# A change to a kernel

A Trainium2 kernel in raw Bass for eight cores. Each change is traced through the code before it is run; then its result is given, and at the end why.

## The inputs

From the reference program:

~~~python
kernel_name = 'mk_adaln_attn_ffn_d1_seqx_r4_9bdb05'
~~~

The reference program's inputs, by name, type and shape, before any split over the cores:

~~~text
x: float32 [4, 512, 512]
cond_2048: float32 [4, 512]
L0_cond_W_ih: float32 [512, 1536]
L0_cond_W_hh: float32 [512, 1536]
L0_cond_b_ih: float32 [1536]
L0_cond_b_hh: float32 [1536]
L0_attn_w_q_a: float32 [512, 384]
L0_attn_q_a_ln: float32 [384]
L0_attn_w_q_b: float32 [384, 3072]
L0_attn_w_kv_a: float32 [512, 192]
L0_attn_kv_a_ln: float32 [128]
L0_attn_w_kv_b: float32 [128, 4096]
L0_attn_w_out: float32 [2048, 512]
L0_cond2_rms_weight: float32 [512]
L0_cond2_Wk: float32 [512, 512]
L0_cond2_Wo: float32 [512, 512]
L0_cond2_ln_gamma: float32 [512]
L0_cond2_ln_beta: float32 [512]
L0_ffn_W_up: float32 [2048, 512]
L0_ffn_W_gate: float32 [2048, 512]
L0_ffn_W_down: float32 [512, 2048]
~~~

## The kernel

This version passes the check below. Parts that the changes do not touch are left out, as marked.

~~~python
from contextlib import ExitStack
import concourse.bass as bass
import numpy as np
from concourse import mybir
F32 = mybir.dt.float32
F16 = mybir.dt.float16
BF16 = mybir.dt.bfloat16
ACT = mybir.ActivationFunctionType
ALU = mybir.AluOpType
AX_X = mybir.AxisListType.X
NCORES = 8
P = 128
B, T, D = 4, 512, 512
HALVES = NCORES // B
C = D // P
NT = T // P
NH = 16
QL, KL = 384, 128
DN, DR, DV = 128, 64, 128
QC = QL // P
F = 2048
# ... lines 22 to 25 left out
QSCALE = float(1.0 / np.sqrt(DN + DR))
RMS_EPS = 1e-6
TERN_EPS = 1e-8
UP = 64.0
# ... lines 30 to 32 left out
GATES = 3
GC = GATES * C
TW = 512
NPIECE = 3 * C * F // TW
HALF_P = P // 2
WIDTHS = (P, HALF_P)
TILES = [(0, P)] + [(start, HALF_P) for start in range(P, T, HALF_P)]
UNITS = [(q, tuple(range(h, h + P // width))) for q, (_, width) in enumerate(TILES) for h in range(0, NH, P // width)]
NU = len(UNITS)
FIRST = [next(g for g, unit in enumerate(UNITS) if unit[0] == q) for q in range(len(TILES))]
FIRST_UNIT = {P: 13, HALF_P: 12}
LATENT = {P: dict(q=(1, 2, 3), kv=(4, 5), keep_q=3, keep_kv=5, squares=(4, 6), keys=7, sums=(7, 8), mean=8, diagonal=9,
                  spread=11, scale=11, parts=12, rows=13),
# ... lines 46 to 48 left out
PHASES = {P: dict(project_rope=1, project=1, copy_q=1, rotate=2, scores_latent=6, scores_rope=6, row_max=6, exponent=7,
                  normalise=7, turn_probs=9, copy_probs=9, values=11, copy_o=11, output=14),
          HALF_P: dict(project_rope=1, project=1, copy_q=1, rotate=1, scores_latent=4, scores_rope=5, row_max=5,
                       exponent=6, normalise=6, turn_probs=8, copy_probs=8, values=12, copy_o=12, output=15)}
SPLIT_PHASES = dict(low_q=2, low_probs=9)
SPLIT = len(TILES) - 2
# ... lines 55 to 63 stand in the diff
def flat(x):
    return x.rearrange("p a b -> p (a b)")
def rope_leads(g):
    return len(UNITS[g][1]) > 1 or UNITS[g][1][0] % 2 == 0
def ropes_until(g):
    return sum(rope_leads(i) for i in range(g + 1))
def background():
    parts = {}
    at = 0
    for g, (q, _) in enumerate(UNITS[:FIRST[-1]]):
# ... lines 74 to 77 left out
        phases = {**PHASES[pace], **(SPLIT_PHASES if before_last else AT_END[pace].get(FIRST[q + 1] - g, {}))}
# ... lines 79 to 87 left out
def key_chunks(q):
    end = sum(TILES[q])
    return [(k, min(P, end - k * P)) for k in range((end + P - 1) // P)]
def build(nc, a):
    tern_scratch = nc.dram_tensor("tern_scratch", [3, P, C * F], F16, kind="Internal").ap()
    with ExitStack() as ctx:
        def sem(name):
            return ctx.enter_context(nc.semaphore(name))
        def sb(stack, name, shape, dt=F32):
            return stack.enter_context(nc.sbuf_tensor(name, shape, dt))
        bank = [ctx.enter_context(nc.psum_tensor(f"bank{i}", [P, 512], F32)) for i in range(8)]
        ident = sb(ctx, "ident", [P, P])
# ... lines 100 to 102 left out
        x1_t = sb(ctx, "x1_t", [P, C, T])
# ... lines 104 to 110 left out
        ld_tern = [sem(f"ld_tern_{w}") for w in ("up", "gate", "down")]
        with ExitStack() as st:
            recurrence_and_attention(nc, a, tern_scratch, sem, lambda *r: sb(st, *r), bank, ident, ones, minus_half,
                                     x1_t, block_parts, w_scale, late, tern, ld_tern, mix_w, small, ld_small)
        with ExitStack() as st:
            mixing_and_expert(nc, a, sem, lambda *r: sb(st, *r), bank, ident, ones, minus_half, x1_t, block_parts, w_scale,
                              tern, ld_tern, mix_w, small, ld_small)
def recurrence_and_attention(nc, a, tern_scratch, sem, sb, bank, ident, ones, minus_half, x1_t, block_parts, w_scale, late,
# ... lines 119 to 127 stand in the diff
    wqk_mem = sb("wqk_mem", [P, NH * QL])
    wqk = wqk_mem[:].bitcast(F16).rearrange("p (h s n) -> p h s n", h=NH, s=2)
    w_raw = wqk_mem[:].rearrange("p (c n) -> p c n", c=C)
    wvo_mem = sb("wvo_mem", [P, NH * D])
    wvo = wvo_mem[:].bitcast(F16).rearrange("p (h s n) -> p h s n", h=NH, s=2)
    w_ih = wvo_mem[:, 0:3 * C * D].rearrange("p (c n) -> p c n", c=C)
    gate_in = late[:, 2 * half_cols:].rearrange("p (m t) -> p m t", m=GC)
# ... lines 135 to 142 left out
    fold_in = sb("fold_in", [P, 2, QL + KL + DV + D])
    fold_flat = flat(fold_in[:])
    prob, prob_t = (fold_flat[:, i * 2 * T:(i + 1) * 2 * T].rearrange("p (s n) -> p s n", s=2) for i in range(2))
# ... lines 146 to 159 left out
    w_qa = sb("w_qa", [P, 2, C, QL], F16)
    w_kva = sb("w_kva", [P, 2, C, 2 * P], F16)
    qa_raw = wvo_mem[:, 3 * C * D:3 * C * D + C * QL].rearrange("p (c n) -> p c n", c=C)
    kva_raw = wqk_mem[:, 12 * QL:12 * QL + C * 2 * P].rearrange("p (c n) -> p c n", c=C)
    rope = sb("rope", [P, T])
    rope_q = sb("rope_q", [P, 2, T])
    dup = sb("dup", [P, P])
    ident_bf = sb("ident_bf", [P, P], BF16)
    causal = sb("causal", [P, sum(WIDTHS)], BF16)
    ln_q = sb("ln_q", [P, QC])
    ln_kv = sb("ln_kv", [P, 1])
# ... lines 171 to 177 left out
    q_t = sb("q_t", [P, 2, P])
    q_rot = sb("q_rot", [P, 2, P])
    split_q = flat(q_t[:]).bitcast(F16).rearrange("p (i s n) -> p i s n", i=2, s=2)
    split_prob = flat(prob_t).bitcast(F16).rearrange("p (i s n) -> p i s n", i=2, s=2)
    split_kv = raw[:, 0].bitcast(F16).rearrange("p (s n) -> p s n", s=2)
    split_rows = raw[:, 1].bitcast(F16).rearrange("p (s k n) -> p s k n", s=2, k=NT)
    negmax = sb("negmax", [P, 2])
# ... lines 185 to 207 stand in the diff
    ld_mix, mix_high, mix_out = sem("ld_mix"), sem("mix_high"), sem("mix_out")
    blocks_summed, blocks_high = sem("blocks_summed"), sem("blocks_high")
# ... lines 210 to 214 left out
    keys_high, keys_low, q_low, probs_low = sem("keys_high"), sem("keys_low"), sem("q_low"), sem("probs_low")
# ... lines 216 to 220 left out
    h_done, h_low, h_put, h_kept = sem("h_done"), sem("h_low"), sem("h_put"), sem("h_kept")
# ... lines 222 to 228 left out
    tr_mm, pt_done, pv_mm, o_done, y_mm, x1_done = (sem("tr_mm"), sem("pt_done"), sem("pv_mm"), sem("o_done"),
                                                    sem("y_mm"), sem("x1_done"))
    GI_STEP = 2
# ... lines 232 to 238 stand in the diff
    LIMITS_SET = 3
    START = {start + width: q for q, (start, width) in enumerate(TILES[:-1])}
    def latent_at(t):
        for end, q in START.items():
            phases = LATENT[TILES[q][1]]
# ... lines 244 to 247 left out
    def vector_has_work(t):
        if any(name in ("low_q", "low_probs", "copy_o", "normalise", "row_max", "rotate", "add_attention", "sum_blocks")
               for name, _ in parts_at.get(t, ())):
            return True
        head, k = divmod(t - FOLD_STEP, FOLD_PACE)
        if 0 <= head < NH and (k != 1 or head % 2 == 0):
# ... lines 254 to 260 stand in the diff
        return sum(TERN_AT[2 * i + 2] < t for i in range(NPIECE))
    gi_cells = gate_in[:, 0:2 * C]
    turn_cells = turn[:].rearrange("p g k s -> p (g k) s")
# ... lines 264 to 271 stand in the diff
            sp.dma_start(x_t[:, :, 0:P], a["x_t"][:, :, 0:P]).then_inc(ld_x[0], 16)
            def load_whh(c):
                sp.dma_start(w_raw[:, c], a["w_hh"][:, c]).then_inc(ld_whh[c], 16)
            def load_wih(c):
# ... lines 276 to 305 stand in the diff
                        sp.wait_ge(mix_out, 4 * C)
                    if pair >= 2:
                        sp.wait_ge(rope_out, pair - 1)
                    sp.dma_start(w_rope_in[:, pair % 2], a["w_rope"][:, pair]).then_inc(ld_rope[pair % 2], 16)
            for name, dst in small.items():
                sp.dma_start(dst[:], a[name]).then_inc(ld_small, 16)
            sp.wait_ge(tern_stored, 16 * NPIECE)
            sp.wait_ge(r_and_s, 2 * T)
            sp.wait_ge(n_put, T)
            sp.wait_ge(rz_put, T)
            for w in range(3):
                sp.dma_start(tern[w], tern_scratch[w]).then_inc(ld_tern[w], 16)
        @block.tensor
# ... lines 319 to 324 stand in the diff
                    mm = pe.matmul((rope_bank, s_bank)[i % 2][:, 0:P], w_ih[:, c, m * P:m * P + P],
                                   x_t[:, c, tile * P:tile * P + P], start=(c == 0), stop=(c == C - 1))
                if part == 1:
                    mm.then_inc(gi_mm, 1)
            def fold_qk(head):
                pe.wait_ge(ld_fold[head % 2], head // 2 * 16 + 16)
                if head == 0:
                    pe.wait_ge(gi_first, 2)
                else:
                    pe.wait_ge(qk_out, head)
                for m in range(QC):
                    mm = pe.matmul(q_bank[:, m * P:m * P + P], fold_in[:, head % 2, m * P:m * P + P],
# ... lines 337 to 342 stand in the diff
                    pe.wait_ge(vo_out, head)
                cols = slice(half * D // 2, half * D // 2 + D // 2)
                mm = pe.matmul(rope_bank[:, cols], fold_in[:, head % 2, QL + KL:QL + KL + DV],
                               fold_in[:, head % 2, QL + KL + DV:][:, cols], start=True, stop=True)
# ... lines 347 to 430 left out
            def value_rows(q):
# ... lines 432 to 437 left out
                first, end = start // P * P, start + width
                pe.transpose(turn_bank[0:end - first, 0:P], kv_t[:, first:end], ident[:]).then_inc(kvr_mm, 1)
            def project_rope(g):
                q, heads = UNITS[g]
                width = TILES[q][1]
                if g == FIRST[q]:
                    pe.wait_ge(krot_done, q + 1)
                    pe.wait_ge(qlat_parts, q + 1)
                    if q == 0:
                        pe.wait_ge(rope_out, NH // 2)
                else:
                    pe.wait_ge(rot_done, g)
                for i in range(max(len(heads) // 2, 1)):
                    for m in range(QC):
                        for n, (w, part) in enumerate(PRODUCTS):
                            mm = pe.matmul(rope_bank[:, i * width:i * width + width],
                                           w_rope[:, heads[0] // 2 + i, w, m * P:m * P + P], q_parts[:, part, m, 0:width],
                                           start=(m == 0 and n == 0), stop=(m == QC - 1 and n == 2))
                mm.then_inc(rope_mm, 1)
# ... lines 457 to 470 stand in the diff
            def scores_latent(g):
                q, _ = UNITS[g]
                start, width = TILES[q]
                end = start + width
                if q >= SPLIT:
                    pe.wait_ge(q_low, g - SPLIT_UNIT + 1)
                    if g == FIRST[q]:
                        pe.wait_ge(keys_low, 2 * (q - SPLIT) + 3)
# ... lines 479 to 491 left out
            def scores_rope(g):
                q, _ = UNITS[g]
                start, width = TILES[q]
                end, mask = start + width, sum(w for w in WIDTHS if w > width)
# ... lines 496 to 500 left out
            def turn_probs(g):
                q, _ = UNITS[g]
                pe.wait_ge(norm_done, g + 1)
                if g == FIRST[q]:
                    if q >= SPLIT:
                        pe.wait_ge(keys_low, 2 * (q - SPLIT) + 4)
                    else:
# ... lines 508 to 519 stand in the diff
                if q >= SPLIT:
                    pe.wait_ge(probs_low, g - SPLIT_UNIT + 1)
                else:
                    pe.wait_ge(pt_done, g + 1)
                if g == FIRST[q]:
                    pe.wait_ge(lat_done, 4 * q + 4)
                else:
                    pe.wait_ge(o_done, g)
# ... lines 528 to 533 stand in the diff
                                           stop=(k == len(chunks) - 1 and n == 2))
                    mm.then_inc(pv_mm, 1)
                    return
                for k, rows in chunks:
                    mm = pe.matmul(o_bank[:, 0:P], kv_rows[0:rows, k, :], prob_t[0:rows, g % 2, k * P:k * P + P],
                                   start=(k == 0), stop=(k == len(chunks) - 1))
                mm.then_inc(pv_mm, 1)
            def output(g):
                q, heads = UNITS[g]
                width = TILES[q][1]
                pe.wait_ge(o_done, g + 1)
                if g == FIRST[q] and q > 0:
                    pe.wait_ge(x1_done, q)
                for i, head in enumerate(heads):
                    for c in range(C):
                        for n, (w, part) in enumerate(PRODUCTS):
                            mm = pe.matmul(y_bank[:, c * width:c * width + width], wvo[:, head, w, c * P:c * P + P],
                                           o_parts[:, g % 2, part, i * width:i * width + width],
                                           start=(head == 0 and c == 0 and n == 0),
                                           stop=(head == NH - 1 and c == C - 1 and n == 2), skip_group_check=True)
                mm.then_inc(y_mm, 1)
# ... lines 555 to 601 left out
            busy = set(range(GI_STEP, GI_STEP + N_GI))
            busy.update(FOLD_STEP + FOLD_PACE * head + k for head in range(NH) for k in range(3))
            for at, parts in parts_at.items():
# ... lines 605 to 624 stand in the diff
                between(t)
                if t not in busy:
                    if t > 0:
                        pe.wait_ge(turned, 3 * t)
                    stay_warm(rz_bank[0:1, 2 * P:4 * P], w_high[:, 0, 0:2 * P], WARM)
                step(t)
            last = len(TILES) - 1
# ... lines 632 to 673 stand in the diff
        def _(act):
            def split_high(c):
                act.wait_ge(ld_whh[c], 16)
                act.activation(w_high[:, c], w_raw[:, c], ACT.Copy).then_inc(w_split[0], 1)
            def split_low(c):
                act.wait_ge(w_split[1], c + 1)
                act.activation(w_low[:, c], w_raw[:, c], ACT.Copy, scale=LOW).then_inc(w_split[2], 1)
            def keep_gate_input(i):
                tile, m = divmod(i, GC)
                act.wait_ge(gi_mm, GATES + i - GC + 1)
                act.activation(gate_in[:, m, tile * P:tile * P + P], (rope_bank, s_bank)[i % 2][:, 0:P], ACT.Identity,
                               scale=UP * (2 if m >= 2 * C else 1), bias=in_bias[:, m:m + 1]).then_inc(gi_kept, 1)
            def step(t):
# ... lines 687 to 691 left out
                act.activation(h_arg[:, :, 1:4:2], n_sum[:, :, 5].unsqueeze(2).to_broadcast([P, C, 2]), ACT.Tanh,
                               scale=0.5 / UP).then_inc(n_gate, 1)
                if t + 1 < T:
                    put_rz(t + 1)
            def keep_state(t):
                act.wait_ge(h_done, 2 * t + 3)
                if t + 1 < T:
                    act.activation(h_arg[:, :, 0:3:2], h_full[:, :, 4].unsqueeze(2).to_broadcast([P, C, 2]), ACT.Copy,
                                   scale=1.0 / UP).then_inc(h_put, 1)
                    put_n(t + 1)
                act.wait_ge(h_low, t + 2)
# ... lines 703 to 708 stand in the diff
            def abs_sums(i):
                act.wait_ge(ld_raw[i % 2], i // 2 * 16 + 16)
                act.activation(abs_out[:], raw[:, i % 2], ACT.Abs,
                               accum_out=abs_part[:, i // (NPIECE // 3), i % (NPIECE // 3):i % (NPIECE // 3) + 1]
# ... lines 713 to 719 stand in the diff
                    act.activation(w_kva[:, 0, c], kva_raw[:, c], ACT.Copy, scale=UP).then_inc(lat_w_high, 1)
            def squares(q, i):
# ... lines 722 to 732 left out
            def keep_value_rows(q):
                rows = key_chunks(q)[-1][1]
                act.wait_ge(kvr_mm, q + 1)
                if q > 0:
                    act.wait_ge(pv_mm, FIRST[q])
# ... lines 738 to 743 left out
            def copy_q(g):
                act.wait_ge(proj_mm, g + 1)
# ... lines 746 to 752 stand in the diff
                act.wait_ge(max_done, g + 1)
                if g >= 2:
# ... lines 755 to 757 left out
            def keys_before(i):
                act.wait_ge(tern_done, 2 * NPIECE)
                act.wait_ge((lat_done, kvr_done)[i], (4 * SPLIT, SPLIT)[i])
                if i == 0:
                    act.activation(split_kv[:, 0, 0:SPLIT_KEYS], kv_t[:, 0:SPLIT_KEYS], ACT.Copy).then_inc(keys_high, 1)
# ... lines 763 to 773 left out
            def output_high(g):
                act.wait_ge(pv_mm, g + 1)
                if g >= 2:
                    act.wait_ge(y_mm, g - 1)
                act.activation(o_parts[:, g % 2, 0], o_bank[:, 0:P], ACT.Copy).then_inc(o_high, 1)
            def copy_probs(g):
                chunks = key_chunks(UNITS[g][0])
                act.wait_ge(tr_mm, g + 1)
                if g >= 2:
                    act.wait_ge(pv_mm, g - 1)
# ... lines 784 to 789 stand in the diff
                    k, rows = part
                    cp = act.activation(out[0:rows, k * P:k * P + P], turn_bank[0:rows, k * P:k * P + P], ACT.Copy)
                cp.then_inc(pt_done, 1)
            def between(t):
# ... lines 794 to 796 left out
                if 0 <= head < NH:
                    if k == 0:
                        act.wait_ge(qk_mm, head + 1)
# ... lines 800 to 852 left out
            for m in range(C):
                kept = act.activation(gate_in[:, m, 0:P], q_bank[:, m * P:m * P + P], ACT.Identity, scale=UP,
# ... lines 855 to 864 left out
            last = len(TILES) - 1
# ... lines 866 to 868 left out
            keep_keys(last)
            query_high(last)
            new_keys(last)
# ... lines 872 to 886 stand in the diff
            act.wait_ge(blocks_summed, NBLK)
            act.activation(block_parts[:, 0], block_t[:], ACT.Copy).then_inc(blocks_high, 1)
        @block.vector
        def _(dve):
# ... lines 891 to 901 stand in the diff
                    dve.tensor_reduce(pre[:, i], turn_sums[i], AX_X, ALU.add).then_inc(signal, 1)
                dve.wait_ge(rz_mm, t + 1)
                dve.wait_ge(rz_put, t + 1)
                dve.transpose(turn[:, 0, :, 1:33], rz_bank[:, 0:P]).then_inc(turned, 1)
                dve.transpose(turn[:, 1, 0:C // 2, 1:33], rz_bank[:, P:P + HALF_P]).then_inc(turned, 1)
                gate(0, r_pre)
                dve.transpose(turn[:, 1, C // 2:, 1:33], rz_bank[:, P + HALF_P:2 * P]).then_inc(turned, 1)
# ... lines 909 to 967 left out
            def rotate(g):
                q, heads = UNITS[g]
                start, width = TILES[q]
                dve.wait_ge(rope_mm, ropes_until(g))
                if g >= 2:
                    dve.wait_ge(s_mm, g - 1)
                for i, head in enumerate(heads):
                    rows = slice(head % 2 * DR, head % 2 * DR + DR)
                    for j in range(2):
                        mul = dve.tensor_tensor(q_rot[j * DR:j * DR + DR, g % 2, i * width:i * width + width],
                                                rope_bank[rows, i // 2 * width:i // 2 * width + width],
                                                rope_q[rows, j, start:start + width], ALU.mult)
                mul.then_inc(rot_done, 1)
            def low_keys_before(i):
# ... lines 982 to 987 left out
                dve.tensor_tensor(out, whole, high, ALU.subtract).then_inc(keys_low, 1)
            def low_new_keys(q):
                start, width = TILES[q]
                dve.wait_ge(keys_high, 2 * (q - SPLIT) + 3)
                dve.tensor_tensor(split_kv[:, 1, start:start + width], kv_t[:, start:start + width],
                                  split_kv[:, 0, start:start + width], ALU.subtract).then_inc(keys_low, 1)
            def low_new_rows(q):
                rows = key_chunks(q)[-1][1]
                dve.wait_ge(keys_high, 2 * (q - SPLIT) + 4)
                dve.tensor_tensor(split_rows[0:rows, 1, NT - 1, :], turn_bank[0:rows, 0:P],
# ... lines 998 to 1006 stand in the diff
                low = dve.tensor_tensor(split_prob[:, g % 2, 1, 0:whole], turned_bank(g)[:, 0:whole],
                                        split_prob[:, g % 2, 0, 0:whole], ALU.subtract)
                if rows < P:
# ... lines 1010 to 1012 left out
                low.then_inc(probs_low, 1)
            def row_max(g):
                end = sum(TILES[UNITS[g][0]])
# ... lines 1016 to 1018 left out
            def normalise(g):
                end = sum(TILES[UNITS[g][0]])
# ... lines 1021 to 1025 left out
            def copy_o(g):
                dve.wait_ge(o_high, g + 1)
                dve.tensor_tensor(o_parts[:, g % 2, 1], o_bank[:, 0:P], o_parts[:, g % 2, 0], ALU.subtract
                                  ).then_inc(o_done, 1)
            def add_attention(q):
                start, width = TILES[q]
                dve.wait_ge(y_mm, FIRST[q + 1] if q + 1 < len(TILES) else NU)
                dve.scalar_tensor_tensor(x1_t[:, :, start:start + width],
                                         y_bank[:, 0:C * width].rearrange("p (c n) -> p c n", c=C), 1.0 / UP,
                                         x1_t[:, :, start:start + width], ALU.mult, ALU.add).then_inc(x1_done, 1)
# ... lines 1036 to 1057 left out
            def sum_blocks(q):
                start, width = TILES[q]
                dve.wait_ge(x1_done, q + 1)
                for n in range(NBLK):
                    if start < n * BLK + BLK <= start + width:
                        dve.tensor_reduce(block_t[:, :, n:n + 1], x1_t[:, :, n * BLK:n * BLK + BLK], AX_X, ALU.add
                                          ).then_inc(blocks_summed, 1)
# ... lines 1065 to 1139 left out
            for x, value in ((n_coef[:, :, 0], 0.0), (n_coef[:, :, 1:3], 1.0), (n_coef[:, :, 4:6], 1.0), (n_bank[:], 0.0),
                             (h_coef[:, :, 0], 0.0), (h_coef[:, :, 1], -1.0), (h_coef[:, :, 3], 1.0),
                             (h_coef[:, :, 4], UP / 2), (h_coef[:, :, 5], 1.0), (h_coef[:, :, 6], 1.0 / LOW),
# ... lines 1143 to 1149 stand in the diff
                                     ).then_inc(bias_step, 1)
            dve.wait_ge(bias_step, 2)
            for cells in (slice(0, 2 * C), slice(2 * C, GC)):
                dve.tensor_scalar(in_bias[:, cells], in_bias[:, cells], UP, None, ALU.mult).then_inc(bias_step, 1)
            dve.wait_ge(cleared, 1)
            dve.tensor_scalar(h_parts[:, :, 6], h0[:], UP / LOW, None, ALU.mult)
            dve.tensor_scalar(h_parts[:, :, 5], h0[:], UP, None, ALU.mult).then_inc(h_done, 1)
# ... lines 1157 to 1170 stand in the diff
            last = len(TILES) - 1
            copy_o(FIRST[-1] - 1)
# ... lines 1173 to 1199 stand in the diff
            add_attention(last)
            sum_blocks(last)
# ... lines 1202 to 1204 left out
        def _(pool):
# ... lines 1206 to 1214 left out
            def roots(q):
                rows = TILES[q][1]
                pool.wait_ge(ms_done, 2 * q + 2)
                pool.tensor_tensor(rms[0:rows], rms[0:rows], minus_half[0:rows, 0:1].to_broadcast([rows, 2]), ALU.pow
                                   ).then_inc(rms_done, 1)
# ... lines 1220 to 1226 stand in the diff
                pool.wait_ge(abs_done, NPIECE - 1 + i)
                load_raw(i, NPIECE + i)
# ... lines 1229 to 1237 left out
def mixing_and_expert(nc, a, sem, sb, bank, ident, ones, minus_half, x1_t, block_parts, w_scale, tern, ld_tern, mix_w,
# ... lines 1239 to 1242 left out
    key_w, query, gamma_t, beta_t, half_pick = (small[n] for n in ("key_w", "query", "gamma_t", "beta_t", "half_pick"))
# ... lines 1244 to 1461 left out
def _tables():
    eye = np.eye(P, dtype=np.float32)
    half = np.arange(P) % DR
# ... lines 1465 to 1469 left out
    return {
# ... lines 1471 to 1475 left out
        "causal": np.concatenate([np.where(k[:, :w] > q[:, :w] % w, np.float32(-1e30), np.float32(0)) for w in WIDTHS],
                                 axis=1),
    }
def kernel(x, cond_2048, L0_cond_W_ih, L0_cond_W_hh, L0_cond_b_ih, L0_cond_b_hh, L0_attn_w_q_a, L0_attn_q_a_ln,
# ... lines 1480 to 1490 left out
    def gate_cols(w):
        rows = w.shape[0]
        r, z, n = (w[:, g * D:(g + 1) * D] for g in range(3))
        rz = np.stack([r.reshape(rows, 4, P), z.reshape(rows, 4, P)], axis=2).reshape(rows, RZ)
        return np.concatenate([rz, n.reshape(rows, 4, C, 32).transpose(0, 2, 1, 3).reshape(rows, D)], axis=1)
    def state_cols(w):
        rows = w.shape[0]
        return w.reshape(rows, GATES, 4, C, 32).transpose(0, 1, 3, 2, 4).reshape(rows, GATES * D)
    x, cond = np32(x), np32(cond_2048)
    b_ih, b_hh = (state_cols(np32(b)[None])[0].reshape(GC, P).T for b in (L0_cond_b_ih, L0_cond_b_hh))
    t = _tables()
    arrays = dict(t)
    arrays["causal"] = t["causal"].astype(ml_dtypes.bfloat16)
# ... lines 1504 to 1510 stand in the diff
    arrays["fold"] = np.concatenate([w_qb[:, :, :DN].transpose(1, 2, 0), w_kvb[:, :, :DN].transpose(1, 2, 0),
                                     w_kvb[:, :, DN:].transpose(1, 2, 0), w_o], axis=2)
# ... lines 1513 to 1516 left out
    w_kva = np32(L0_attn_w_kv_a)
    arrays["w_qa"] = state_tiles(np32(L0_attn_w_q_a))
    arrays["w_kva"] = state_tiles(np.concatenate([w_kva[:, :KL], rotary(w_kva[:, KL:])], axis=1))
# ... lines 1520 to 1527 left out
    arrays["ffn"] = np.stack([tiles(np32(w).T).reshape(P, -1) for w in (L0_ffn_W_up, L0_ffn_W_gate, L0_ffn_W_down)])
    def own(core):
        b, half = divmod(core, HALVES)
# ... lines 1531 to 1537 stand in the diff
    aps = {k: nc.dram_tensor(f"in_{k}", v.shape, mybir.dt.from_np(v.dtype), kind="ExternalInput").ap()
           for k, v in maps[0].items()}
# ... lines 1540 to 1544 left out
~~~

## The check

Each version is built for the chip and then run in the instruction-level simulator with its race detector on. The run must end, and the outputs must be finite and agree with the reference within bounds. A version can fail by a data race, a semaphore race, a deadlock, NaN or inf, wrong values, a read of memory that it has not written, or a refusal by the build. The simulator fills memory that was never written with NaN and refuses most reads of bytes that still belong to an earlier tile. The race detector takes semaphore waits and drains, with what follows from them, as order. Queue order serves between TensorE's matmuls and transposes, except in the row-tile case below; on another engine it does not order a compute instruction's write after an earlier compute instruction's read, whatever the distance. It also counts as data races, when nothing orders them, two engines on one PSUM bank and 32-partition quadrant, reads included; two matmuls from different row tiles of one tiling mode into one bank and quadrant; and two Pool instructions in which different Q7 cores both read or both write the same 16 partitions, the cores being counted from each operand's start partition. A wait on an engine's compute instruction covers its earlier compute instructions. Most reads of SBUF or PSUM bytes last written under another tensor's name are refused, padding included.

## Change 1, to the kernel above

~~~diff
--- before.py
+++ after.py
@@ -55,9 +55,9 @@
 SPLIT_UNIT = FIRST[SPLIT]
 SPLIT_KEYS = TILES[SPLIT][0]
 SPLIT_STEP = SPLIT_KEYS + HALF_P - 1
-AT_END = {P: {}, HALF_P: {2: dict(output=14), 1: dict(values=14, copy_o=14, output=17)}}
+AT_END = {P: {}, HALF_P: {2: dict(output=14), 1: dict(values=14, copy_o=14, output=16)}}
 WARM = 4
-WARM_LATENTS = (14, 6)
+WARM_LATENTS = (8, 6)
 WARM_DRAIN = 8
 WARM_MIX = (4, 24, 8, 6)
 HALF_TW = TW // 2
@@ -119,9 +119,8 @@
                              tern, ld_tern, mix_w, small, ld_small):
     x_t = sb("x_t", [P, C, T])
     parts_mem = sb("parts_mem", [P, QL + 2 * P])
-    in_bias = sb("in_bias", [P, GC])
-    state_bias = sb("state_bias", [P, GC])
-    h0 = sb("h0", [P, C])
+    first_mem = sb("first_mem", [P, 2 * GC + C])
+    in_bias, state_bias, h0 = first_mem[:, 0:GC], first_mem[:, GC:2 * GC], first_mem[:, 2 * GC:]
     half_cols = C * 3 * D // 2
     w_high = late[:, 0:half_cols].bitcast(F16).rearrange("p (c n) -> p c n", c=C)
     w_low = late[:, half_cols:2 * half_cols].bitcast(F16).rearrange("p (c n) -> p c n", c=C)
@@ -185,23 +184,28 @@
     row_sum = sb("row_sum", [P, 2])
     row_inv = sb("row_inv", [P, 2])
     rz_bank, n_bank, y_bank, q_bank, s_bank, turn_bank, rope_bank, o_bank = bank
+    def q_out(g):
+        return rz_bank if g > FIRST[-1] and (g - FIRST[-1]) % 2 else q_bank
     def turned_bank(g):
         return score_bank(g - 1) if g == NU - 1 else turn_bank
     def score_bank(g):
         return n_bank if g > FIRST[-1] and (g - FIRST[-1]) % 2 else s_bank
     ld_whh = [sem(f"ld_whh{c}") for c in range(C)]
-    ld_wih = [sem(f"ld_wih{c}") for c in range(C)]
-    ld_x = [sem("ld_x_first"), sem("ld_x_rest")]
+    ld_wih = [sem(f"ld_wih{c}") for c in range(C - 1)]
+    ld_wih_last = [sem(f"ld_wih_last_{gate}") for gate in ("r", "z", "n")]
+    ld_x = [sem(f"ld_x{tile}") for tile in range(NT)]
     ld_const = sem("ld_const")
     ld_att = sem("ld_att")
     ld_lat_w = [sem("ld_w_qa"), sem("ld_w_kva")]
     lat_w_high, lat_w_out = sem("lat_w_high"), sem("lat_w_out")
-    ld_fold = [sem("ld_fold0"), sem("ld_fold1")]
+    ld_fold = [sem("ld_fold_qk0"), sem("ld_fold_qk1")]
+    ld_fold_vo = [sem("ld_fold_vo0"), sem("ld_fold_vo1")]
     ld_raw = [sem("ld_raw0"), sem("ld_raw1")]
     cleared, filled = sem("cleared"), sem("filled")
     w_split = [sem("w_split_high"), sem("w_split_rest"), sem("w_split_low")]
     bias_step = sem("bias_step")
-    gi_mm, gi_kept, gi_first = sem("gi_mm"), sem("gi_kept"), sem("gi_first")
+    gi_mm, gi_kept, gi_first, gi_rest = sem("gi_mm"), sem("gi_kept"), sem("gi_first"), sem("gi_rest")
+    FIRST_COLS = 16
     qk_mm, qk_high, qk_out = sem("qk_mm"), sem("qk_high"), sem("qk_out")
     vo_mm, vo_high, vo_out = sem("vo_mm"), sem("vo_high"), sem("vo_out")
     ld_rope, rope_high, rope_out = [sem("ld_rope0"), sem("ld_rope1")], sem("rope_high"), sem("rope_out")
@@ -232,7 +236,7 @@
     N_GI = 2 * GC * (NT - 1)
     FOLD_STEP = GI_STEP + N_GI + 2
     FOLD_PACE = 3
-    ABS_STEP = 2
+    ABS_STEP = 8
     MIX_STEP, MIX_PACE = 33, 4
     LAT_W_STEP = 15
     LIMIT_STEP = ABS_STEP + 2 * NPIECE + 2
@@ -254,7 +258,8 @@
             return True
         _, r, phases = latent_at(t)
         return r is not None and r in [phases[name] for name in ("keep_q", "keep_kv", "mean", "diagonal", "scale", "parts")]
-    TERN_AT = [t for t in range(LIMIT_STEP + 2, T) if not vector_has_work(t)][:2 * NPIECE + 1]
+    TERN_AT = [t for t in range(LIMIT_STEP + 2, SPLIT_STEP - 3) if not vector_has_work(t)]
+    TERN_AT = [TERN_AT[j * len(TERN_AT) // (2 * NPIECE + 1)] for j in range(2 * NPIECE + 1)]
     assert len(TERN_AT) == 2 * NPIECE + 1 and TERN_AT[-1] < SPLIT_STEP
     tern_at = {t: j for j, t in enumerate(TERN_AT)}
     def pieces_before(t):
@@ -264,8 +269,8 @@
     turn_sums = [turn[:, i, :, 0:3] for i in range(2)]
     n_terms = n_bank[:, 0:6 * C].rearrange("p (m s) -> p m s", s=6)
     h_arg = n_bank[:, 8 * C:16 * C].rearrange("p (m s) -> p m s", s=8)
-    N_CONST = 4
-    N_ATT = 8
+    N_CONST = 1
+    N_ATT = 19
     with nc.Block() as block:
         @block.sync
         def _(sp):
@@ -276,30 +281,54 @@
                 sp.dma_start(w_ih[:, c], a["w_ih"][:, c]).then_inc(ld_wih[c], 16)
             load_whh(0)
             load_wih(0)
-            for dst, src in ((ident, "ident"), (in_bias, "in_bias"), (state_bias, "state_bias"), (h0, "h0")):
-                sp.dma_start(dst[:], a[src]).then_inc(ld_const, 16)
             load_whh(1)
             load_whh(2)
             load_wih(1)
             load_whh(3)
             load_wih(2)
-            load_wih(3)
-            sp.dma_start(x_t[:, :, P:], a["x_t"][:, :, P:]).then_inc(ld_x[1], 16)
-            sp.dma_start(qa_raw, a["w_qa"]).then_inc(ld_lat_w[0], 16)
+            sp.dma_start(first_mem[:], a["first"]).then_inc(ld_const, 16)
+            for g in range(GATES):
+                cols = slice(g * D, g * D + D)
+                sp.dma_start(w_ih[:, C - 1, cols], a["w_ih"][:, C - 1, cols]).then_inc(ld_wih_last[g], 16)
+            def load_x(tile):
+                cols = slice(tile * P, tile * P + P)
+                sp.dma_start(x_t[:, :, cols], a["x_t"][:, :, cols]).then_inc(ld_x[tile], 16)
+            load_x(1)
+            for c in range(C):
+                sp.wait_ge(h_kept, 5 + c)
+                sp.dma_start(qa_raw[:, c], a["w_qa"][:, c]).then_inc(ld_lat_w[0], 16)
             sp.wait_ge(w_split[2], C)
-            sp.dma_start(kva_raw, a["w_kva"]).then_inc(ld_lat_w[1], 16)
-            for dst, src in ((rope, "rope"), (rope_q, "rope_q"), (dup, "dup"),
-                             (ident_bf, "ident_bf"), (causal, "causal"), (ln_q, "ln_q"), (ln_kv, "ln_kv"),
-                             (x1_t, "x_t")):
-                sp.dma_start(dst[:], a[src]).then_inc(ld_att, 16)
+            for c in range(C):
+                sp.wait_ge(h_kept, 12 + c)
+                sp.dma_start(kva_raw[:, c], a["w_kva"][:, c]).then_inc(ld_lat_w[1], 16)
+            for tile in (2, 3):
+                sp.wait_ge(h_kept, 14 + 2 * tile)
+                load_x(tile)
+            late_loads = [(ident, "ident"), (rope, "rope"), (dup, "dup"), (ident_bf, "ident_bf"), (causal, "causal"),
+                          (ln_q, "ln_q"), (ln_kv, "ln_kv")]
+            halves = [(rope_q[:, j, half:half + T // 2], a["rope_q"][:, j, half:half + T // 2])
+                      for j in range(2) for half in (0, T // 2)]
+            quarters = [(x1_t[:, c, half:half + T // 2], a["x_t"][:, c, half:half + T // 2])
+                        for c in range(C) for half in (0, T // 2)]
+            pieces = [(dst[:], a[src]) for dst, src in late_loads] + halves + quarters
+            assert len(pieces) == N_ATT
             for i in range(2 * C):
                 if i > 0:
                     sp.wait_ge(mix_out, 2 * i)
+                else:
+                    sp.wait_ge(h_kept, 25)
                 sp.dma_start(mix_in, a[("wk_t", "wo_t")[i // C]][:, i % C]).then_inc(ld_mix, 16)
+                for j, (dst, src) in enumerate(pieces[3 * i:3 * i + 3]):
+                    if j > 0 and i > 0:
+                        sp.wait_ge(h_kept, MIX_STEP + MIX_PACE * (i - 1) + 3 + j)
+                    sp.dma_start(dst, src).then_inc(ld_att, 16)
             for head in range(NH):
                 if head >= 2:
                     sp.wait_ge(vo_mm, head - 1)
-                sp.dma_start(fold_in[:, head % 2], a["fold"][head]).then_inc(ld_fold[head % 2], 16)
+                sp.dma_start(fold_in[:, head % 2, 0:QL + KL], a["fold"][head, :, 0:QL + KL]).then_inc(ld_fold[head % 2], 16)
+                if head >= 2:
+                    sp.wait_ge(qk_mm, head)
+                sp.dma_start(fold_in[:, head % 2, QL + KL:], a["fold"][head, :, QL + KL:]).then_inc(ld_fold_vo[head % 2], 16)
                 if head % 2 == 0:
                     pair = head // 2
                     if pair == 0:
@@ -319,6 +348,10 @@
         def _(pe):
             def gate_input(i, part):
                 tile, m = divmod(i, GC)
+                if part == 0 and m == 0:
+                    pe.wait_ge(ld_x[tile], 16)
+                if part == 0 and i == GC:
+                    pe.wait_ge(gi_rest, 1)
                 if part == 0 and i >= GC + 2:
                     pe.wait_ge(gi_kept, i - GC - 1)
                 for c in (2 * part, 2 * part + 1):
@@ -337,6 +370,8 @@
                                    fold_in[:, head % 2, QL:QL + KL], start=True, stop=True)
                 mm.then_inc(qk_mm, 1)
             def fold_vo(head, half):
+                if half == 0:
+                    pe.wait_ge(ld_fold_vo[head % 2], head // 2 * 16 + 16)
                 if half == 0 and head == 0:
                     pe.wait_ge(gi_kept, GC * (NT - 1))
                 elif half == 0:
@@ -457,14 +492,16 @@
             def project(g):
                 q, heads = UNITS[g]
                 width = TILES[q][1]
-                if g > FIRST[q] and q >= SPLIT:
+                if g > FIRST[-1]:
+                    pe.wait_ge(q_low, g - 1 - SPLIT_UNIT)
+                elif g > FIRST[q] and q >= SPLIT:
                     pe.wait_ge(q_low, g - SPLIT_UNIT)
                 elif g > FIRST[q]:
                     pe.wait_ge(q_copied, g)
                 for i, head in enumerate(heads):
                     for m in range(QC):
                         for n, (w, part) in enumerate(PRODUCTS):
-                            mm = pe.matmul(q_bank[:, i * width:i * width + width], wqk[:, head, w, m * P:m * P + P],
+                            mm = pe.matmul(q_out(g)[:, i * width:i * width + width], wqk[:, head, w, m * P:m * P + P],
                                            q_parts[:, part, m, 0:width], start=(m == 0 and n == 0),
                                            stop=(m == QC - 1 and n == 2))
                 mm.then_inc(proj_mm, 1)
@@ -508,12 +545,14 @@
                         pe.wait_ge(kvr_done, q + 1)
                 if g == NU - 1:
                     pe.wait_ge(exp_done, g)
+                    pe.wait_ge(q_low, g - SPLIT_UNIT)
                 elif g > SPLIT_UNIT:
                     pe.wait_ge(probs_low, g - SPLIT_UNIT)
                 elif g > 0:
                     pe.wait_ge(pt_done, g)
                 for k, rows in key_chunks(q):
-                    tr = pe.transpose(turned_bank(g)[0:rows, k * P:k * P + P], prob[:, g % 2, k * P:k * P + rows], ident[:])
+                    out = q_bank if g == NU - 1 and k >= NT // 2 else turned_bank(g)
+                    tr = pe.transpose(out[0:rows, k * P:k * P + P], prob[:, g % 2, k * P:k * P + rows], ident[:])
                 tr.then_inc(tr_mm, 1)
             def values(g):
                 q, _ = UNITS[g]
@@ -528,6 +567,8 @@
                 chunks = key_chunks(q)
                 if q >= SPLIT:
                     for k, rows in chunks:
+                        if g == NU - 1 and k == NT // 2:
+                            pe.wait_ge(probs_low, g - SPLIT_UNIT + 2)
                         for n, (w, part) in enumerate(PRODUCTS):
                             mm = pe.matmul(o_bank[:, 0:P], split_rows[0:rows, w, k, :],
                                            split_prob[0:rows, g % 2, part, k * P:k * P + P], start=(k == 0 and n == 0),
@@ -605,20 +646,24 @@
                 if any(name in ("project", "scores_latent", "scores_rope", "values", "output") for name, _ in parts):
                     busy.add(at)
             for end in START:
-                busy.update(range(end + 1, end + LATENT[TILES[START[end]][1]]["kv"][1] + 1))
+                phases = LATENT[TILES[START[end]][1]]
+                busy.update(range(end + 1, end + phases["kv"][1] + 1))
+                busy.update(end + r for r in (*phases["sums"], phases["spread"]))
             pe.wait_ge(cleared, 1)
             pe.wait_ge(filled, 2)
             pe.wait_ge(ld_x[0], 16)
             for c in range(C):
-                pe.wait_ge(ld_wih[c], 16)
                 for g, out in enumerate((q_bank, y_bank, s_bank)):
+                    if c == C - 1:
+                        pe.wait_ge(ld_wih_last[g], 16)
+                    elif g == 0:
+                        pe.wait_ge(ld_wih[c], 16)
                     for k in range(C):
                         m = g * C + k
                         mm = pe.matmul(out[:, k * P:k * P + P], w_ih[:, c, m * P:m * P + P], x_t[:, c, 0:P],
                                        start=(c == 0 and k == 0), stop=(c == C - 1), skip_group_check=True)
                     if c == C - 1:
                         mm.then_inc(gi_mm, 1)
-            pe.wait_ge(ld_x[1], 16)
             pe.wait_ge(w_split[0], C)
             pe.wait_ge(w_split[2], C)
             for t in range(T):
@@ -632,42 +677,40 @@
             def warm(count):
                 stay_warm(rz_bank[0:1, 0:2 * P], wqk[:, 0, 0, 0:2 * P], count)
             pe.wait_ge(turned, 3 * T)
-            values(FIRST[-1] - 1)
             for m in range(QC):
                 latent_q(last, m)
+            values(FIRST[-1] - 1)
             for i in range(2):
                 latent_kv(last, i)
-            output(FIRST[-1] - 1)
             spread_keys(last)
             for half in range(2):
                 square_sums(last, half)
+            output(FIRST[-1] - 1)
             warm(WARM_LATENTS[0])
             spread_rms(last)
             warm(WARM_LATENTS[1])
             value_rows(last)
             first = FIRST[-1]
-            def projections(g):
-                if rope_leads(g):
-                    project_rope(g)
-                project(g)
-            projections(first)
+            project_rope(first)
+            project(first)
+            project(first + 1)
+            project_rope(first + 1)
             for v in range(first, NU):
                 scores_latent(v)
                 scores_rope(v)
                 if v >= first + 2:
                     values(v - 2)
-                if v + 1 < NU:
-                    projections(v + 1)
-                    if v >= first + 1:
-                        turn_probs(v - 1)
-                    if v >= first + 2:
-                        output(v - 2)
-            turn_probs(NU - 2)
-            output(NU - 3)
+                if v + 2 < NU:
+                    project_rope(v + 2)
+                    project(v + 2)
+                if first + 1 <= v:
+                    turn_probs(v - 1)
+                if v >= first + 2:
+                    output(v - 2)
             turn_probs(NU - 1)
             values(NU - 2)
+            output(NU - 2)
             values(NU - 1)
-            output(NU - 2)
             output(NU - 1)
             warm(WARM_DRAIN)
         @block.scalar
@@ -703,6 +746,8 @@
                 act.activation(hist[:, :, :, t].rearrange("p s c -> p c s"), h_parts[:, :, 4:6], ACT.Copy
                                ).then_inc(h_kept, 1)
             def put_n(t):
+                if t == FIRST_COLS:
+                    act.wait_ge(gi_rest, 1)
                 act.activation(n_terms[:, :, 5], gate_in[:, 2 * C:, t], ACT.Copy).then_inc(n_put, 1)
             def put_rz(t):
                 act.activation(turn_cells[:, :, 0], gi_cells[:, :, t], ACT.Copy).then_inc(rz_put, 1)
@@ -713,7 +758,7 @@
                                ).then_inc(abs_done, 1)
             def split_latent_weights(i):
                 c = i % C
-                act.wait_ge(ld_lat_w[i // C], 16)
+                act.wait_ge(ld_lat_w[i // C], 16 * C)
                 if i < C:
                     act.activation(w_qa[:, 0, c], qa_raw[:, c], ACT.Copy, scale=UP).then_inc(lat_w_high, 1)
                 else:
@@ -746,7 +791,7 @@
                 if g >= 2:
                     act.wait_ge(s_mm, g - 1)
                 split = UNITS[g][0] >= SPLIT
-                act.activation(split_q[:, g % 2, 0] if split else q_t[:, g % 2], q_bank[:, 0:P], ACT.Copy,
+                act.activation(split_q[:, g % 2, 0] if split else q_t[:, g % 2], q_out(g)[:, 0:P], ACT.Copy,
                                scale=QSCALE / UP).then_inc(q_copied, 1)
             def exponent(g):
                 end = sum(TILES[UNITS[g][0]])
@@ -784,6 +829,11 @@
                 whole = [k for k, rows in chunks if rows == P]
                 part = chunks[-1] if chunks[-1][1] < P else None
                 out = split_prob[:, g % 2, 0] if UNITS[g][0] >= SPLIT else prob_t[:, g % 2]
+                if g == NU - 1:
+                    for half, from_bank in enumerate((turned_bank(g), q_bank)):
+                        cols = slice(half * T // 2, half * T // 2 + T // 2)
+                        act.activation(out[:, cols], from_bank[:, cols], ACT.Copy).then_inc(pt_done, 1)
+                    return
                 if whole:
                     cp = act.activation(out[:, 0:len(whole) * P], turned_bank(g)[:, 0:len(whole) * P], ACT.Copy)
                 if part:
@@ -872,15 +922,15 @@
             keep_value_rows(last)
             first = FIRST[-1]
             copy_q(first)
+            copy_q(first + 1)
             for v in range(first, NU):
-                if v + 1 < NU:
-                    if v >= first + 2:
-                        output_high(v - 2)
-                    copy_q(v + 1)
+                if v >= first + 2:
+                    output_high(v - 2)
+                if v + 2 < NU:
+                    copy_q(v + 2)
                 exponent(v)
                 if v >= first + 1:
                     copy_probs(v - 1)
-            output_high(NU - 3)
             copy_probs(NU - 1)
             output_high(NU - 2)
             output_high(NU - 1)
@@ -891,11 +941,12 @@
             def split_rest(c):
                 dve.wait_ge(w_split[0], c + 1)
                 dve.tensor_tensor(w_raw[:, c], w_raw[:, c], w_high[:, c], ALU.subtract).then_inc(w_split[1], 1)
-            def keep_first_inputs(g, bank):
+            def keep_first_inputs(g, bank, start, end):
                 cells = slice(g * C, g * C + C)
                 return dve.scalar_tensor_tensor(
-                    gate_in[:, cells, 0:P], bank[:].rearrange("p (k n) -> p k n", k=C), UP * (2 if g == 2 else 1),
-                    in_bias[:, cells].unsqueeze(2).to_broadcast([P, C, P]), ALU.mult, ALU.add)
+                    gate_in[:, cells, start:end], bank[:].rearrange("p (k n) -> p k n", k=C)[:, :, start:end],
+                    UP * (2 if g == 2 else 1), in_bias[:, cells].unsqueeze(2).to_broadcast([P, C, end - start]),
+                    ALU.mult, ALU.add)
             def step(t):
                 def gate(i, signal):
                     dve.wait_ge(turned, 3 * t + 1 + 2 * i)
@@ -998,9 +1049,16 @@
                                   split_rows[0:rows, 0, NT - 1, :], ALU.subtract).then_inc(keys_low, 1)
             def low_q(g):
                 dve.wait_ge(q_copied, g + 1)
-                dve.scalar_tensor_tensor(split_q[:, g % 2, 1], q_bank[:, 0:P], QSCALE / UP, split_q[:, g % 2, 0], ALU.mult,
-                                         ALU.subtract).then_inc(q_low, 1)
+                dve.scalar_tensor_tensor(split_q[:, g % 2, 1], q_out(g)[:, 0:P], QSCALE / UP, split_q[:, g % 2, 0],
+                                         ALU.mult, ALU.subtract).then_inc(q_low, 1)
             def low_probs(g):
+                if g == NU - 1:
+                    for half, from_bank in enumerate((turned_bank(g), q_bank)):
+                        cols = slice(half * T // 2, half * T // 2 + T // 2)
+                        dve.wait_ge(pt_done, g + 1 + half)
+                        dve.tensor_tensor(split_prob[:, g % 2, 1, cols], from_bank[:, cols],
+                                          split_prob[:, g % 2, 0, cols], ALU.subtract).then_inc(probs_low, 1)
+                    return
                 dve.wait_ge(pt_done, g + 1)
                 chunks = key_chunks(UNITS[g][0])
                 whole, (k, rows) = sum(rows == P for _, rows in chunks) * P, chunks[-1]
@@ -1143,7 +1201,8 @@
                              (h_coef[:, :, 7], 0.0), (h_parts[:], 0.0), (rz_bank[:], 0.0)):
                 fill = dve.memset(x, value)
             fill.then_inc(cleared, 1)
-            split_rest(0)
+            for c in range(C):
+                split_rest(c)
             dve.wait_ge(ld_const, 16 * N_CONST)
             dve.tensor_tensor(in_bias[:, 0:2 * C], in_bias[:, 0:2 * C], state_bias[:, 0:2 * C], ALU.add).then_inc(bias_step, 1)
             dve.scalar_tensor_tensor(in_bias[:, 2 * C:], in_bias[:, 2 * C:], 2.0, state_bias[:, 2 * C:], ALU.mult, ALU.add
@@ -1157,14 +1216,12 @@
             dve.wait_ge(h_done, 1)
             dve.scalar_tensor_tensor(h_parts[:, :, 4], h0[:], UP, h_parts[:, :, 5], ALU.mult, ALU.subtract
                                      ).then_inc(h_low, 1)
-            split_rest(1)
-            for c in range(2, C):
-                split_rest(c)
             dve.wait_ge(bias_step, 4)
-            for g, out in ((1, y_bank), (2, s_bank)):
-                dve.wait_ge(gi_mm, g + 1)
-                kept = keep_first_inputs(g, out)
-            kept.then_inc(gi_first, 1)
+            dve.wait_ge(gi_mm, 2)
+            keep_first_inputs(1, y_bank, 0, P)
+            dve.wait_ge(gi_mm, 3)
+            keep_first_inputs(2, s_bank, 0, FIRST_COLS).then_inc(gi_first, 1)
+            keep_first_inputs(2, s_bank, FIRST_COLS, P).then_inc(gi_rest, 1)
             for t in range(T):
                 step(t)
                 between(t)
@@ -1173,27 +1230,29 @@
             for i in range(3):
                 keep_latents(last, i)
             mean_squares(last)
-            add_attention(last - 1)
             rms_on_diagonal(last)
             scale_latents(last)
             query_low(last)
             low_new_keys(last)
             low_new_rows(last)
-            sum_blocks(last - 1)
             first = FIRST[-1]
             rotate(first)
             low_q(first)
+            rotate(first + 1)
+            low_q(first + 1)
+            add_attention(last - 1)
             for v in range(first, NU):
                 row_max(v)
-                if v + 1 < NU:
-                    if v >= first + 2:
-                        copy_o(v - 2)
-                    rotate(v + 1)
-                    low_q(v + 1)
+                if v >= first + 2:
+                    copy_o(v - 2)
+                if v + 2 < NU:
+                    rotate(v + 2)
+                    low_q(v + 2)
                 normalise(v)
                 if v >= first + 1:
                     low_probs(v - 1)
-            copy_o(NU - 3)
+                if v == first:
+                    sum_blocks(last - 1)
             low_probs(NU - 1)
             copy_o(NU - 2)
             copy_o(NU - 1)
@@ -1220,7 +1279,9 @@
             pool.memset(ones[:], 1.0).then_inc(filled, 1)
             pool.memset(minus_half[:], -0.5).then_inc(filled, 1)
             for i in range(NPIECE):
-                if i >= 2:
+                if i < 2:
+                    pool.wait_ge(h_kept, 3 * i + 2)
+                else:
                     pool.wait_ge(abs_done, i - 1)
                 load_raw(i, i)
             for i in range(2):
@@ -1504,7 +1565,6 @@
     arrays["ident_bf"] = t["ident"].astype(ml_dtypes.bfloat16)
     arrays["w_ih"] = tiles(state_cols(np32(L0_cond_W_ih)))
     arrays["w_hh"] = state_tiles(gate_cols(np32(L0_cond_W_hh)))
-    arrays["in_bias"], arrays["state_bias"] = b_ih, b_hh
     w_qb = np32(L0_attn_w_q_b).reshape(QL, NH, DN + DR)
     w_kvb = np32(L0_attn_w_kv_b).reshape(KL, NH, DN + DV)
     w_o = np32(L0_attn_w_out).reshape(NH, DV, D)
@@ -1531,7 +1591,8 @@
         pick = np.zeros((P, HALVES), np.float32)
         pick[:, half] = 1
         return {"x_t": x[b].T.reshape(C, P, T).transpose(1, 0, 2),
-                "h0": cond[b].reshape(4, C, 32).transpose(0, 2, 1).reshape(P, C), "half_pick": pick}
+                "first": np.concatenate([b_ih, b_hh, cond[b].reshape(4, C, 32).transpose(0, 2, 1).reshape(P, C)], axis=1),
+                "half_pick": pick}
     arrays = {k: np.ascontiguousarray(v) for k, v in arrays.items()}
     maps = [{**arrays, **{k: np.ascontiguousarray(v) for k, v in own(core).items()}} for core in range(NCORES)]
     nc = bacc.Bacc("TRN2", target_bir_lowering=False)
~~~

### Trace

1. Hunks in order:
- `AT_END` last output 17→16; `WARM_LATENTS` (14,6)→(8,6).
- `in_bias`, `state_bias`, `h0` become slices of `first_mem` [P,28].
- `q_out(g)` alternates `q_bank`/`rz_bank` in the last tile; new `ld_x0..3`, `ld_wih_last`, `ld_fold_vo`, `gi_rest`.
- `ABS_STEP` 8; `TERN_AT` spread; `N_CONST` 1, `N_ATT` 19.
- SP loads split and paced by `h_kept`; `ident` now counts on `ld_att`.
- PE: gate-input waits, `fold_vo` wait, `project` wait, last `turn_probs` over two banks, `values` mid-wait, `busy`, tail order.
- ACT: `put_n` wait, `16 * C`, split last `copy_probs`, tail. DVE: start order, `low_probs`, tail. Pool: `h_kept` waits. Host: `"first"`.

2. `first_mem`. The columns are 12+12+4=28; `b_ih` and `b_hh` are [128,12] and the reshaped cond is [128,4]. One DMA writes it all, and `ld_const, 16 * N_CONST` is 16. The views are indexed as APs. Layout agrees.

3. Startup on DVE: all `split_rest(c)` now precede the `ld_const` wait. They need `w_split[0]` up to 4, from `split_high`, which needs only `ld_whh`. SP issues those loads with no wait. The ACT start lines are left out, so its interleaving is not visible; no printed ACT line makes `split_high` depend on the bias.

4. First inputs. `gi_mm` becomes 1, 2, 3 for q, y and s banks; DVE waits 2 before `y_bank` and 3 before `s_bank`. `gi_first` then covers n columns 0..15, and `put_n(16)` waits `gi_rest`. Could PE overwrite `s_bank` during the second part? i=12 targets `rope_bank`, and i=13 targets `s_bank`; at i=12 `pe.wait_ge(gi_rest, 1)` stands ahead of both. DVE raises it before step 0, and PE asks at t=2.

5. `w_ih` chunk 3 loads by gate: columns g*512..g*512+511 equal the four m tiles of gate g, each waited. Only `ld_wih[0..2]` are indexed. `x_t` tiles 1, 2, 3 are waited at i=12, 24, 36 (t=2, 26, 50); loads 2 and 3 go out at `h_kept` 18 and 20. Reached in time.

6. SP waits as a cycle? The `qa` pieces need `h_kept` 5..8, `kva` 12..15. Latent weights start at step 15, after these counts can be met by the earlier steps. `ld_lat_w` is waited at 64, the total of four DMAs. `kva_raw` covers part of `w_raw`, but `w_split[2] >= C` still precedes it.

7. Mix loads: pieces are 7+4+8=19, matching `N_ATT`; eight rounds of three cover them. In round 1, waits are `mix_out` 2, then `h_kept` 37, 38. Round 2's `mix_in` is wanted around t=41. The last timed wait is round 5, j=2: 33+16+5=54, before fold step 76. No cycle.

8. `ident` now arrives later. Its users in `recurrence_and_attention` are transposes and latent work after t=128. The `ld_att` waits are in left-out lines. `dup`, `ident_bf` and `causal` sat in that group already and are used by the same phases; nothing printed uses `ident` before it.

9. Fold. Head 2: SP waits `vo_mm` 1 (head 0 finished both halves), loads qk; waits `qk_mm` 2, loads vo. PE does qk(1) from earlier loads, so 2 arrives. `fold_vo` waits `head // 2 * 16 + 16` on its own parity: head 15 needs 128, eight loads. Slot reuse is safe because `vo_mm` follows both reads.

10. `TERN_AT` picks 97 of the idle steps in 108..443. With fewer than 97 idle steps the indices would repeat, and the length assert would not notice. Is that likely? The phases leave idle steps in each 64-step window and the former list also fit 97 below 447; the range loses nine at most. The exact count needs left-out lines, so a small risk remains.

11. Tail units: tiles give FIRST[5]=48, FIRST[6]=56, NU=64. `project(57)` uses `rz_bank`; `turned, 3 * T` was waited, and `warm` is PE's own write. `project(58)` needs low_q(56): `q_low >= 58-1-48=9`, which counts 48..56. `project(59)` needs 10, covering 57. Correct by bank.

12. Tail order by hand. PE: rope(56), proj(56), proj(57), rope(57) waiting `rot_done` 57, which is rotate(56). v=56: scores, rope(58) needing rotate(57). DVE's add_attention(5) needs `y_mm` 56 from output(55), earlier on PE. Then row_max(56), rotate(58) needing `s_mm` 57, low_q(58) needing copy_q(58). ACT copies it before exponent(56). v=57: rope(59) needs rotate(58), present; turn_probs(56) needs normalise(56). v=58: values(56) needs low_probs(56), from DVE v=57 after ACT copy_probs(56); output(56) needs copy_o(56), which DVE does after row_max(58), and `x1_done` 6. All advance.

13. Slots in the same stretch: copy_q(58) overwrites `split_q` slot 0 after `s_mm` 57, meaning scores(56) is done. copy_q(57) waits 56. rotate has the same guards.

14. `values(55)` now follows `latent_q(last)` and output(55) follows `square_sums`. Could it cycle? DVE does copy_o(55) before `keep_latents`; in the phases `q=(1,2,3)` ends at `keep_q=3`, so latent_q does not depend on a keep between parts. `latent_kv` comes after values. Latent banks are in left-out lines. The next `y_bank` writer, output(56), waits `x1_done`.

15. Last unit, v=63. turned_bank(63)=score_bank(62)=`s_bank`; `exp_done` 63 covers exponent(62). Chunks 2, 3 go to `q_bank`; its last reader is low_q(62), and `q_low` 15 covers 48..62. `tr_mm` sits on the last transpose. ACT reads s then q, raising `pt_done` to 64 and 65. DVE reads `s_bank` after 64, while ACT may read `q_bank`: different banks. DVE reads `q_bank` after 65.

16. `values(63)` waits `probs_low` 16, then at k=2 waits 17; DVE gives 15 by unit 62, then two more. Its `o_done` 63 comes from copy_o(62), placed after low_probs(63), which needs turn_probs(63) and copy_probs(63). PE runs turn_probs(63), values(62), output(62), values(63). output_high(62) waits `pv_mm` 63 and `y_mm` 61, both reached. The final warm follows `o_done` 64, after low_q(63) read `rz_bank`.

17. Pool's first raw loads wait `h_kept` 2 and 5, while `abs_sums` starts at step 8. `load_raw` afterwards keeps its `abs_done` waits.

18. Weighing: no printed line gives a fault. The riskiest new access is the last transpose into `q_bank`, closed by `pe.wait_ge(q_low, g - SPLIT_UNIT)`. Remaining doubt lies in unseen latent banks, the `ident` wait and the idle-step count. The forecast is a pass.

Verdict before the run: it passes the check (chance of passing: 80 in 100).

### Result

The version passed the check.

## Why change 1 passed

A near version failed with a data race:

~~~text
PsumBankConflict: PSUM bank conflict (core 0): DVE READ(bank4) and the earlier Activation READ(bank4) both use PSUM bank 4, partitions 0-31, and nothing orders them: the earlier instruction is Activation instruction #4055 and engine DVE is only synchronized with Activation instructions through #4054.
Prior Instruction I-47548 : ACT Activation out=[dt.float16@fold_in_set+3328:[[4608, 128], [1, 256]]] in=[dt.float32@bank4_set+256:[[512, 128], [1, 256]], 0, 1, 0] func=ActivationFunctionType.Copy  update:S[pt_done]++1
[cut]
~~~

From that version to this one:

~~~diff
--- before.py
+++ after.py
@@ -546,4 +546,5 @@
                 if g == NU - 1:
                     pe.wait_ge(exp_done, g)
+                    pe.wait_ge(q_low, g - SPLIT_UNIT)
                 elif g > SPLIT_UNIT:
                     pe.wait_ge(probs_low, g - SPLIT_UNIT)
@@ -551,5 +552,6 @@
                     pe.wait_ge(pt_done, g)
                 for k, rows in key_chunks(q):
-                    tr = pe.transpose(turned_bank(g)[0:rows, k * P:k * P + P], prob[:, g % 2, k * P:k * P + rows], ident[:])
+                    out = q_bank if g == NU - 1 and k >= NT // 2 else turned_bank(g)
+                    tr = pe.transpose(out[0:rows, k * P:k * P + P], prob[:, g % 2, k * P:k * P + rows], ident[:])
                 tr.then_inc(tr_mm, 1)
             def values(g):
@@ -829,6 +831,7 @@
                 out = split_prob[:, g % 2, 0] if UNITS[g][0] >= SPLIT else prob_t[:, g % 2]
                 if g == NU - 1:
-                    for half in (slice(0, T // 2), slice(T // 2, T)):
-                        act.activation(out[:, half], turned_bank(g)[:, half], ACT.Copy).then_inc(pt_done, 1)
+                    for half, from_bank in enumerate((turned_bank(g), q_bank)):
+                        cols = slice(half * T // 2, half * T // 2 + T // 2)
+                        act.activation(out[:, cols], from_bank[:, cols], ACT.Copy).then_inc(pt_done, 1)
                     return
                 if whole:
@@ -1051,8 +1054,8 @@
             def low_probs(g):
                 if g == NU - 1:
-                    for half in range(2):
+                    for half, from_bank in enumerate((turned_bank(g), q_bank)):
                         cols = slice(half * T // 2, half * T // 2 + T // 2)
                         dve.wait_ge(pt_done, g + 1 + half)
-                        dve.tensor_tensor(split_prob[:, g % 2, 1, cols], turned_bank(g)[:, cols],
+                        dve.tensor_tensor(split_prob[:, g % 2, 1, cols], from_bank[:, cols],
                                           split_prob[:, g % 2, 0, cols], ALU.subtract).then_inc(probs_low, 1)
                     return
~~~

The near version broke at unit 63, where Vector starts subtracting the first half while Scalar is still copying the second. `copy_probs` raises `pt_done` to 64 after the first copy and 65 after the second; `low_probs` waits for `g + 1 + half`. At 64 only the first copy is ordered before Vector. The rule, from the check and the PSUM page, is that two engines on one bank and quadrant with nothing ordering them conflict, reads included.

In the near version both halves came from `turned_bank(g)`, which is `score_bank(62)`, `s_bank`, bank 4. The message names Scalar's read at `bank4_set+256`, instruction #4055, the second half. Vector is synchronized only through #4054; that is what `pt_done` 64 gives, and the second-half subtraction waits for 65, so its read is the first-half subtraction. The columns were disjoint, but the bank was the same.

Here `out = q_bank if g == NU - 1 and k >= NT // 2 else turned_bank(g)` puts chunks 2 and 3 in bank 3, and both `enumerate((turned_bank(g), q_bank))` loops read accordingly. At 64 Vector reads bank 4 while Scalar reads bank 3; at 65 both copies are done.

The new write to `q_bank` is ordered by `pe.wait_ge(q_low, g - SPLIT_UNIT)`: 15 counts units 48 to 62, so `low_q(62)` has finished. A version without that wait is not run.

On a chip. No chip run of this version is shown, and a pass in the simulator leaves that open.

The trace in hindsight. The forecast was right. Step 15 decided it: `s_bank` after 64, `q_bank` after 65, "different banks", with `q_low` 15 covering units 48 to 62.

The support of step 14 does not apply to the last tile: "in the phases `q=(1,2,3)` ends at `keep_q=3`" quotes the `LATENT[P]` row, while the last tile is 64 wide, its `HALF_P` row is left out, and `START` covers only `TILES[:-1]`, so the tail's order is written out by hand.

Steps 3, 8, 10 and 14 rested partly on left-out lines: the Scalar start, the `ld_att` waits, the idle-step count and the latent banks. The pass settles those doubts for the check.

To carry over. When a copy out of PSUM is split so that a second engine starts reading the first half from PSUM while the first engine continues, check that the halves lie in different PSUM banks or quadrants, since disjoint columns of one bank and quadrant still conflict. Then check that the borrowed bank's last reader is waited for.
